# Expert FFN pipeline lengthened to a named lag, chosen-weight buffers overlaid on the row buffer, routing scratch rehomed, and the lift step moved from GpSimd to VectorE

A Trainium2 kernel in raw Bass, reviewed for correctness before it was run.

## The reference

~~~python
import numpy as np
import jax
import jax.numpy as jnp
def _softmax(x, axis=-1):
    return jax.nn.softmax(x, axis=axis)
def _gelu(x):
    return jax.nn.gelu(x, approximate=True)
def _silu(x):
    return jax.nn.silu(x)
def _sigmoid(x):
    return jax.nn.sigmoid(x)
def _layernorm(x, axis=-1, eps=1e-05):
    m = jnp.mean(x, axis=axis, keepdims=True)
    v = jnp.var(x, axis=axis, keepdims=True)
    return (x - m) / jnp.sqrt(v + eps)
def _scatter_add(tgt, idx, src, axis=0):
    return tgt.at[idx].add(src)
def _segment_sum(src, seg, n):
    return jax.ops.segment_sum(src, seg, n)
kernel_name = 'mk_recurrent_d1_jaxref_r8_79795c'
def setup_inputs(seed: int=0):
    np.random.seed(seed)
    _w = jnp.asarray
    def _L0_attn_setup():
        import jax, jax.numpy as jnp
        import numpy as np
        from math import sqrt
        D_MODEL = 128
        NUM_HEADS = 16
        D_HEAD = D_MODEL // NUM_HEADS
        THETA = 10000.0
        def _rope(x, freqs):
            xr = x[..., ::2]
            xi = x[..., 1::2]
            cos = jnp.cos(freqs)
            sin = jnp.sin(freqs)
            yr = xr * cos - xi * sin
            yi = xr * sin + xi * cos
            return jnp.stack([yr, yi], axis=-1).reshape(x.shape)
        key = jax.random.key(seed)
        k1, k2, k3 = jax.random.split(key, 3)
        X = jax.random.normal(k1, (4, 256, D_MODEL), dtype=jnp.float32)
        std_kqv = sqrt(2.0 / (D_MODEL + 3 * D_MODEL))
        W_KQV = std_kqv * jax.random.truncated_normal(k2, -3.0, 3.0, (3 * D_MODEL, D_MODEL), dtype=jnp.float32)
        std_o = sqrt(2.0 / (D_MODEL + D_MODEL))
        W_O = std_o * jax.random.truncated_normal(k3, -3.0, 3.0, (D_MODEL, D_MODEL), dtype=jnp.float32)
        return {'X': X, 'W_KQV': W_KQV, 'W_O': W_O}
    _L0_attn_in = _L0_attn_setup()
    def _L0_ffn_setup():
        import jax, jax.numpy as jnp
        import numpy as np
        B, S, D = (1, 256, 128)
        I = 256
        E = 8
        K = 2
        LIMIT = 7.0
        ALPHA = 1.702
        EPS = 1e-05
        def _swiglu(h):
            x_glu = jnp.minimum(h[..., ::2], LIMIT)
            x_lin = jnp.clip(h[..., 1::2], -LIMIT, LIMIT)
            return x_glu * jax.nn.sigmoid(ALPHA * x_glu) * (x_lin + 1.0)
        def _moe(t, gate_w, gate_b, mlp1_w, mlp1_b, mlp2_w, mlp2_b):
            T = t.shape[0]
            logits = t @ gate_w + gate_b
            top_v, top_i = jax.lax.top_k(logits, K)
            probs = jax.nn.softmax(top_v, axis=-1)
            w = jnp.zeros((T, E), t.dtype).at[jnp.arange(T)[:, None], top_i].set(probs)
            def body(acc, ew):
                w1, b1, w2, b2, we = ew
                h = _swiglu(t @ w1 + b1)
                y = h @ w2 + b2
                return (acc + we[:, None] * y, None)
            acc0 = jnp.zeros((T, t.shape[1]), t.dtype)
            acc, _ = jax.lax.scan(body, acc0, (mlp1_w, mlp1_b, mlp2_w, mlp2_b, w.T))
            return acc
        key = jax.random.key(seed)
        ks = jax.random.split(key, 4)
        s = 0.02
        return {'x': jax.random.normal(ks[0], (B, S, D), jnp.float32), 'norm_scale': jnp.ones((D,), jnp.float32), 'gate_w': jax.random.normal(ks[1], (D, E), jnp.float32) * s, 'gate_b': jnp.zeros((E,), jnp.float32), 'mlp1_w': jax.random.normal(ks[2], (E, D, 2 * I), jnp.float32) * s, 'mlp1_b': jnp.zeros((E, 2 * I), jnp.float32), 'mlp2_w': jax.random.normal(ks[3], (E, I, D), jnp.float32) * s, 'mlp2_b': jnp.zeros((E, D), jnp.float32)}
    _L0_ffn_in = _L0_ffn_setup()
    _d = {'L0_attn_X': _L0_attn_in['X'], 'L0_attn_W_KQV': _L0_attn_in['W_KQV'], 'L0_attn_W_O': _L0_attn_in['W_O'], 'L0_ffn_norm_scale': _L0_ffn_in['norm_scale'], 'L0_ffn_gate_w': _L0_ffn_in['gate_w'], 'L0_ffn_gate_b': _L0_ffn_in['gate_b'], 'L0_ffn_mlp1_w': _L0_ffn_in['mlp1_w'], 'L0_ffn_mlp1_b': _L0_ffn_in['mlp1_b'], 'L0_ffn_mlp2_w': _L0_ffn_in['mlp2_w'], 'L0_ffn_mlp2_b': _L0_ffn_in['mlp2_b']}
    _x0 = _d['L0_attn_X']
    _d['L0_attn_X'] = jax.random.normal(jax.random.fold_in(jax.random.key(seed), 1), (8, 512, 128), dtype=_x0.dtype)
    del _x0
    return _d
def reference(L0_attn_X, L0_attn_W_KQV, L0_attn_W_O, L0_ffn_norm_scale, L0_ffn_gate_w, L0_ffn_gate_b, L0_ffn_mlp1_w, L0_ffn_mlp1_b, L0_ffn_mlp2_w, L0_ffn_mlp2_b):
    def _L0_attn_ref(X, W_KQV, W_O):
        import jax, jax.numpy as jnp
        import numpy as np
        from math import sqrt
        D_MODEL = 128
        NUM_HEADS = 16
        D_HEAD = D_MODEL // NUM_HEADS
        THETA = 10000.0
        def _rope(x, freqs):
            xr = x[..., ::2]
            xi = x[..., 1::2]
            cos = jnp.cos(freqs)
            sin = jnp.sin(freqs)
            yr = xr * cos - xi * sin
            yi = xr * sin + xi * cos
            return jnp.stack([yr, yi], axis=-1).reshape(x.shape)
        B, S, D = X.shape
        H, d = (NUM_HEADS, D_HEAD)
        KQV = jnp.einsum('bsd,ed->bse', X, W_KQV)
        K, Q, V = jnp.split(KQV, [D, 2 * D], axis=-1)
        def to_heads(t):
            return t.reshape(B, S, H, d).transpose(0, 2, 1, 3)
        K, Q, V = (to_heads(K), to_heads(Q), to_heads(V))
        inv_freq = 1.0 / THETA ** (jnp.arange(0, d, 2, dtype=jnp.float32) / d)
        pos = jnp.arange(S, dtype=jnp.float32)
        freqs = pos[:, None] * inv_freq[None, :]
        Q = _rope(Q, freqs)
        K = _rope(K, freqs)
        scores = jnp.einsum('bhqd,bhkd->bhqk', Q, K) / sqrt(d)
        causal = jnp.triu(jnp.ones((S, S), dtype=bool), k=1)
        scores = jnp.where(causal, -jnp.inf, scores)
        probs = jax.nn.softmax(scores, axis=-1)
        heads = jnp.einsum('bhqk,bhkd->bhqd', probs, V)
        acts = heads.transpose(0, 2, 1, 3).reshape(B, S, D)
        return jnp.einsum('bsd,ed->bse', acts, W_O)
    def _L0_ffn_ref(x, norm_scale, gate_w, gate_b, mlp1_w, mlp1_b, mlp2_w, mlp2_b):
        import jax, jax.numpy as jnp
        import numpy as np
        B, S, D = (1, 256, 128)
        I = 256
        E = 8
        K = 2
        LIMIT = 7.0
        ALPHA = 1.702
        EPS = 1e-05
        def _swiglu(h):
            x_glu = jnp.minimum(h[..., ::2], LIMIT)
            x_lin = jnp.clip(h[..., 1::2], -LIMIT, LIMIT)
            return x_glu * jax.nn.sigmoid(ALPHA * x_glu) * (x_lin + 1.0)
        def _moe(t, gate_w, gate_b, mlp1_w, mlp1_b, mlp2_w, mlp2_b):
            T = t.shape[0]
            logits = t @ gate_w + gate_b
            top_v, top_i = jax.lax.top_k(logits, K)
            probs = jax.nn.softmax(top_v, axis=-1)
            w = jnp.zeros((T, E), t.dtype).at[jnp.arange(T)[:, None], top_i].set(probs)
            def body(acc, ew):
                w1, b1, w2, b2, we = ew
                h = _swiglu(t @ w1 + b1)
                y = h @ w2 + b2
                return (acc + we[:, None] * y, None)
            acc0 = jnp.zeros((T, t.shape[1]), t.dtype)
            acc, _ = jax.lax.scan(body, acc0, (mlp1_w, mlp1_b, mlp2_w, mlp2_b, w.T))
            return acc
        Bx, Sx, Dx = x.shape
        ms = jnp.mean(x * x, axis=-1, keepdims=True)
        t = (x * jax.lax.rsqrt(ms + EPS) * norm_scale).reshape(Bx * Sx, Dx)
        y = _moe(t, gate_w, gate_b, mlp1_w, mlp1_b, mlp2_w, mlp2_b)
        return x + y.reshape(Bx, Sx, Dx)
    x = L0_attn_X
    xn = _layernorm(x, axis=-1)
    s = _L0_attn_ref(xn, L0_attn_W_KQV, L0_attn_W_O)
    g = _silu(_L0_ffn_ref(xn, L0_ffn_norm_scale, L0_ffn_gate_w, L0_ffn_gate_b, L0_ffn_mlp1_w, L0_ffn_mlp1_b, L0_ffn_mlp2_w, L0_ffn_mlp2_b))
    x = x + s * g
    return x
_drawn_inputs = setup_inputs
def setup_inputs(seed=0):
    import zlib
    import numpy as np
    out = dict(_drawn_inputs(seed))
    spreads = {'L0_ffn_norm_scale': (1.0, 0.6),
     'L0_ffn_gate_b': (0.0, 0.8),
     'L0_ffn_mlp1_b': (0.0, 0.8),
     'L0_ffn_mlp2_b': (0.0, 0.8)}
    factors = {'L0_ffn_gate_w': 8.0, 'L0_ffn_mlp1_w': 8.0, 'L0_ffn_mlp2_w': 8.0}
    for name, (base, spread) in spreads.items():
        noise = np.random.default_rng([zlib.crc32(name.encode()), seed]).standard_normal(out[name].shape)
        drawn = base * np.exp(spread * noise) if base else spread * noise
        out[name] = jnp.asarray(drawn.astype(out[name].dtype))
    for name, factor in factors.items():
        out[name] = (out[name] * factor).astype(out[name].dtype)
    return out
~~~

## The kernel before

This version passed the check below.

Parts that the change does not touch are left out, as marked.

~~~python
from contextlib import ExitStack
import numpy as np
import concourse.bass as bass
from concourse import mybir
F32 = mybir.dt.float32
BF16 = mybir.dt.bfloat16
I32 = mybir.dt.int32
U32 = mybir.dt.uint32
ALU = mybir.AluOpType
ACT = mybir.ActivationFunctionType
AX = mybir.AxisListType
P = 128
B, S, D = 8, 512, 128
H, DH = 16, 8
E, I = 8, 256
NQ = S // P
NT = B * NQ
HG = 4
NG = H // HG
HALF = H // 2
VC = 16
LIMIT, ALPHA, EPS, THETA = 7.0, 1.702, 1e-5, 10000.0
MASKED = -1e30
K_PART = (0, 0, 0, 1, 1, 2)
Q_PART = (0, 1, 2, 0, 1, 0)
MROW = 96
PT_AT = (0, 640, 1024, 512)
PT_COLS = 1280
UNITS = 5
STEPS = UNITS * H // 2
W1_AT, W2_AT, B2_AT, B1_AT = 0, 2 * I, 2 * I + 2 * D, 2 * I + 2 * D + D // 2
W_COLS = B1_AT + 8
GLU_B, LIN_LO, LIN_HI, LIN_B = (B1_AT + 2 * n for n in range(4))
NF = (B * S * 2) // P + E
XBUF, FBUF, WBUF = 3, 3, 3
MASKED_BY_PE = (0, 6, 7)
SELECTS = 3
def every_512(head):
    return bass.AP(tensor=head.tensor, offset=head.offset, ap=[head.ap[0], [512, 3], [1, P]])
def timeline():
    at = {i: [[] for _ in range(STEPS)] for i in range(-2, B + 2)}
    def put(i, k, name, which):
        at[i + k // STEPS][k % STEPS].append((name, which))
    for b in range(B):
        i = b - 2
        q0 = 11 if i >= 0 else 1
        if b >= 2:
            put(i, q0 - 3, "xq", b)
# ... lines 49 to 74 left out
    put(-2, 6, "route", 0)
    put(-2, 8, "wload", 0)
    put(-2, 13, "rowt", 0)
    put(-2, 14, "e2", 0)
    put(-2, 15, "weigh", 0)
    put(-2, 20, "bias", 0)
    put(-1, 30, "bload", 0)
    for n in range(2 * NT):
        put(-1 if n < SCATTER_FIRST else 0, n if n < SCATTER_FIRST else (n - SCATTER_FIRST), "scatter", n)
    for n in range(NF + 2):
        i, k = 1 + n // SLOTS, (n % SLOTS) * STEPS // SLOTS
        if n < NF:
            put(i, k - 3, "xload", n)
            put(i, k - 1, "wcopy", n)
            put(i, k + 2, "H", n)
            put(i, k + 3, "tanh", n)
            put(i, k + 3, "lift", n)
            put(i, k + 4, "glu", n)
        put(i, k, "F", n)
        if n >= 2:
            put(i, k + 1, "yout", n)
    for c in range(B):
        i, k = (6, 10 * c) if c < 4 else (7, 9 * (c - 4))
        for r in range(2 * NQ):
            put(i, k + r, "gather", (c, r))
        put(i, k + 8, "cload", c)
        for m, d in enumerate((9, 10, 11, 12, 14)):
            put(i, k + d, "mix", (c, m))
        put(i, k + 13, "mtanh", c)
        late = (8 - i) * STEPS + 13 if c == B - 1 else k + 8
        put(i, late, "sload", c)
        late = late + 1 if c == B - 1 else k + 15
        put(i, late, "mix", (c, 5))
        put(i, late + 1, "mix", (c, 6))
        put(i, late + 2, "out", c)
    return at
SLOTS = 15
SCATTER_FIRST = 28
TIMELINE = timeline()
RING = ("Q", "V", "F", "H", "OT", "mT", "AT", "WO")
MIX = 7
# ... lines 116 to 125 left out
NTH, RING_USERS = ordinals()
RING_AT = {user: n for n, user in enumerate(RING_USERS)}
def steps():
    for i, ks in TIMELINE.items():
        for k, events in enumerate(ks):
            yield i, k, events
def atleast(eng, sem, n):
    if n > 0:
        eng.wait_ge(sem, n)
def build(nc, x_h, wq_h, wv_h, wo_h, cos_h, sin_h, scale_h, gate_w_h, gate_b_h, w1_h, b1_h, w2_h, b2_h, out_h):
    ctx = ExitStack()
    with ctx:
        def sb(name, shape, dt=F32):
            return ctx.enter_context(nc.sbuf_tensor(name, shape, dt))
        def sem(name):
            return ctx.enter_context(nc.semaphore(name))
        weights = sb("weights", [P, E, W_COLS])
        chosen = sb("chosen", [P, WBUF, W_COLS])
        w1, b1 = weights[:, :, W1_AT:W1_AT + 2 * I], weights[:, :, B1_AT:B1_AT + 4]
        b2 = weights[:, :, B2_AT:B1_AT].bitcast(BF16)
        wq, wv, wo = sb("wq", [P, 4 * P]), sb("wv", [P, D]), sb("wo", [P, D])
        cos, sin = sb("cos", [P, S]), sb("sin", [P, S])
        xall = sb("xall", [P, NT, D])
        qs = [sb(f"qs{n}", [P, H, S], BF16) for n in range(2)]
        ks = [sb(f"ks{n}", [P, H, S], BF16) for n in range(2)]
        probs = sb("probs", [P, 2, HG, PT_COLS])
        vs = sb("vs", [P, NQ, H, VC])
        o_sb, acts, actsT = (sb(n, [P, S]) for n in ("o_sb", "acts", "actsT"))
        s_sb = acts
        qk = sb("qk", [P, 2, S])
        qk_sin = sb("qk_sin", [P, 2, S])
        parts = sb("parts", [P, 2, 3, S], BF16)
        xp = sb("xp", [P, S])
        xs = sb("xs", [P, XBUF, D])
        slot = sb("slot", [P, FBUF, 2 * P])
        glu, lin, tanh_g = (sb(n, [P, 2, I]) for n in ("glu", "lin", "tanh_g"))
        hid = lin
        rowmax = sb("rowmax", [P, NQ, H])
        msplit = sb("msplit", [P, 2, NQ, 3, HALF], BF16)
        mrest = sb("mrest", [P, NQ, HALF])
        mT = sb("mT", [3 * HALF, 2, S], BF16)
        recip = sb("recip", [P, NQ, HG])
        ident, identb = sb("ident", [P, P]), sb("identb", [P, P], BF16)
        mask2 = sb("mask2", [P, 2, P], BF16)
        ones3 = sb("ones3", [P, P], BF16)
        ltri, onesb = sb("ltri", [P, P], BF16), sb("onesb", [P, P], BF16)
        scale, gate = sb("scale", [P, 1]), sb("gate", [P, E])
        gate_b = sb("gate_b", [P, E])
        stats, mv = o_sb[:, 256:256 + NT * 6].rearrange("p (t s) -> p t s", s=6), sb("mv", [P, NT, 2])
        rs, rr, rt = sb("rs", [P, NT]), sb("rr", [P, NT]), sb("rt", [P, NT])
        sq, va = sb("sq", [P, NT]), sb("va", [P, NT])
        b2_parts, b2_raw = sb("b2_parts", [P, 3, E * D // P], BF16), sb("b2_raw", [P, E * D // P])
        wts = sb("wts", [P, 2, NT])
        index = sb("index", [P, 2, NT], U32)
        expert = sb("expert", [1, NF], I32)
        bank = ctx.enter_context(nc.psum_tensor("bank", [P, 8, 512], F32))
        ST_BANK, S_BANK, PV_BANK, RING_BANK = (0, 1), (2, 3), 4, (5, 6, 7)
        LOGIT_BANK, RANK_BANK = S_BANK
        X_AT, Y_AT = slice(0, P), slice(P, 2 * P)
        NE = NT * E
        lg, oh1, oh2, sc1, sc2, posb = (t[:, n, :] for t in (glu, lin, tanh_g) for n in range(2))
        tot, inc, cmpj = (actsT[:, 0:NE], actsT[:, NE:2 * NE], acts[:, 0:NE])
        cbf = acts[:, NE:NE + NE // 2].bitcast(BF16)
        small = chosen[:, 0, :]
        desc, jot, onef, v1, v2, nte, cn, e2, p1, idf = (small[:, NT * n:NT * (n + 1)] for n in range(10))
        desc = desc[:, 0:E]
        tio = small[:, NT * 10:NT * 10 + NF]
        ecmp = chosen[:, 1, 0:NF * E]
        esum, start8 = o_sb[:, 0:NF], o_sb[:, P:P + E]
        xnT = probs[:, 0, :, :].rearrange("p a b -> p (a b)")
        zero = probs[:, 1, 0:2, :].rearrange("p a b -> p (a b)")[:, 0:NF * D // 4]
        def cbuf(n):
            return xall[:, NQ * n:NQ * (n + 1), :]
        y_in = [[cbuf(0), cbuf(1)], [cbuf(2), cbuf(3)]]
        x_c, xn_c, s_c, t_c = cbuf(4), cbuf(5), cbuf(6), cbuf(7)
        def dram(name, shape, dt=F32):
            return nc.dram_tensor(name, shape, dt).ap()
# ... lines 203 to 221 left out
        selected, pv_done, o_copied, acts_done = (sem(n) for n in ("selected", "pv_done", "o_copied", "acts_done"))
        recip_done, pv_zeroed = sem("recip_done"), sem("pv_zeroed")
        split_done, m_written = sem("split_done"), [sem(f"m_written{n}") for n in range(2)]
        m_in = [sem(f"m_in{n}") for n in range(2)]
        stack_in = [[sem(f"stack{par}_in{half}") for half in range(2)] for par in range(2)]
        xq_in, xv_in = sem("xq_in"), sem("xv_in")
        roped, qk_sum, hi_done, rest_done, mid_done, low_done, parts_out = (sem(n) for n in (
            "roped", "qk_sum", "hi_done", "rest_done", "mid_done", "low_done", "parts_out"))
        ready = {n: sem(f"{n}_ready") for n in RING}
        mT_copied, v_copied, aT_copied, s_copied, s_out = (sem(n) for n in (
            "mT_copied", "v_copied", "aT_copied", "s_copied", "s_out"))
        xs_in = [sem(f"xs_in{n}") for n in range(XBUF)]
        y_out = [sem(f"y_out{n}") for n in range(FBUF)]
        slot_copied, halves_read, tanh_done, prod_done, hid_done, lin_biased = (sem(n) for n in (
            "slot_copied", "halves_read", "tanh_done", "prod_done", "hid_done", "lin_biased"))
        c_in, s_in, mix_step, mix_tanh, out_done = (sem(n) for n in ("c_in", "s_in", "mix_step", "mix_tanh", "out_done"))
        gathered = [sem("gathered0"), sem("gathered1")]
        reader = {"Q": (roped, 1), "V": (v_copied, 1), "F": (slot_copied, 1), "H": (halves_read, 2),
                  "OT": (acts_done, 1), "mT": (mT_copied, 1), "AT": (aT_copied, 1), "WO": (s_copied, 1)}
        def ring_bank(user):
            return bank[:, RING_BANK[RING_AT[user] % 3], :]
        def st_units(b, k):
            return b * STEPS + k + 1
        block = ctx.enter_context(nc.Block())
        @block.sync
        def _(sp):
# ... lines 248 to 251 left out
            for b in range(B):
                sp.dma_start(xall[:, NQ * b:NQ * (b + 1), :], x_rows[b]).then_inc(x_in[b], 16)
            for dst, src in ((wq[:, :], wq_h), (scale[:, :], scale_h), (gate[:, :], gate_w_h), (cos[:, :], cos_h),
                             (sin[:, :], sin_h),
                             (gate_b[:, :], gate_b_h.partition_broadcast(P).rearrange("p a e -> p (a e)")),
                             (wv[:, :], wv_h), (wo[:, :], wo_h), (b1, b1_h.rearrange("p (e n) -> p e n", e=E)), (b2_raw[:, :], b2_h)):
                sp.dma_start(dst, src).then_inc(small_in, 16)
            for b in range(B):
                sp.wait_ge(rows_ready, NQ * (b + 1))
                sp.dma_start(xn_rows[b], xall[:, NQ * b:NQ * (b + 1), :]).then_inc(xn_out, 16)
            for b in range(B):
                sp.wait_ge(xnT_copied, b + 1)
# ... lines 264 to 268 left out
            for i, k, events in steps():
                for name, a in events:
                    if name == "xv":
                        if a == 0:
                            sp.wait_ge(xnT_out, 16 * B)
                        sp.wait_ge(ready["Q"], NTH["Q", (min(a + 1, B - 1), 3)])
                        sp.dma_start(xp[:, :], xnT_d[:, a * S:(a + 1) * S]).then_inc(xv_in, 16)
                    elif name == "xq":
                        sp.wait_ge(ready["V"], NTH["V", a - 2])
                        sp.dma_start(xp[:, :], xnT_d[:, a * S:(a + 1) * S]).then_inc(xq_in, 16)
                    elif name == "mout":
# ... lines 280 to 317 left out
                        sp.wait_ge(stacks_made, STACK_SETS)
                        sp.dma_start(b2[0:3, :, :], b2_d.rearrange("c (e n) -> c e n", e=E)).then_inc(bias_in, 16)
                    elif name == "xload":
                        if a == 0:
                            sp.wait_ge(scattered, 16 * 2 * NT)
                        atleast(sp, ready["F"], a - XBUF + 1)
                        sp.dma_start(xs[:, a % XBUF, :], sorted_d[a * P:(a + 1) * P, :]).then_inc(xs_in[a % XBUF], 16)
                    elif name == "yout":
                        sp.wait_ge(slot_copied, a + 1)
                        sp.dma_start(y_d[(a - 2) * P:(a - 1) * P, :], slot[:, a % FBUF, Y_AT]).then_inc(y_out[a % FBUF], 16)
                    elif name == "WO":
                        sp.wait_ge(s_copied, a + 1)
                        sp.dma_start(s_rows[a], s_sb[:, :].rearrange("p (t d) -> p t d", t=NQ)).then_inc(s_out, 16)
                    elif name == "cload":
                        atleast(sp, mix_step, MIX * a)
                        sp.dma_start(x_c, x_rows[a]).then_inc(c_in, 16)
                        sp.dma_start(xn_c, xn_rows[a]).then_inc(c_in, 16)
                    elif name == "sload":
                        atleast(sp, mix_step, MIX * a)
                        sp.wait_ge(s_out, 16 * (a + 1))
                        sp.dma_start(s_c, s_rows[a]).then_inc(s_in, 16)
# ... lines 339 to 343 left out
            for s in range(FBUF):
                sp.wait_ge(y_out[s], 16 * NF // FBUF)
        @block.gpsimd
        def _(pool):
            n_made = [0]
            def made(ins):
                n_made[0] += 1
                ins.then_inc(consts_made, 1)
                return n_made[0]
            nc.gpsimd.memset(ident[:, :], 0.0).then_inc(ident_made, 1)
            pool.wait_ge(ident_made, 1)
            nc.gpsimd.affine_select(out=ident[:, :], in_=ident[:, :], compare_op=ALU.not_equal, fill=1.0,
                                    base=0, pattern=[[-1, P]], channel_multiplier=1).then_inc(ident_made, 1)
            nc.gpsimd.memset(zero, 0.0).then_inc(zeroed, 1)
            made(nc.gpsimd.memset(mask2[:, :, :], 0.0))
            made(nc.gpsimd.memset(ltri[:, :], 1.0))
            made(nc.gpsimd.memset(onesb[:, :], 1.0))
            b = made(nc.gpsimd.memset(ones3[:, :], 0.0))
            pool.wait_ge(consts_made, b)
            b = made(nc.gpsimd.memset(ones3[0:3, :], 1.0))
            pool.wait_ge(consts_made, b)
            made(nc.gpsimd.affine_select(out=mask2[:, :, :], in_=mask2[:, :, :], compare_op=ALU.is_ge, fill=MASKED,
                                         base=0, pattern=[[0, 2], [-1, P]], channel_multiplier=1))
            made(nc.gpsimd.affine_select(out=ltri[:, :], in_=ltri[:, :], compare_op=ALU.is_gt, fill=0.0,
                                         base=0, pattern=[[1, P]], channel_multiplier=-1))
            pool.wait_ge(ident_made, 2)
            made(nc.gpsimd.tensor_copy(identb[:, :], ident[:, :]))
            made(nc.gpsimd.iota(desc, pattern=[[-1, E]], base=E, channel_multiplier=0, allow_small_or_imprecise_dtypes=True))
# ... lines 372 to 375 left out
            for n, t in enumerate(ks + qs):
                nc.gpsimd.memset(t[:, :, :].bitcast(F32), 0.0).then_inc(stacks_made, 1)
            nc.gpsimd.memset(vs[:, :, :, :], 0.0).then_inc(stacks_made, 1)
            nc.gpsimd.memset(weights[:, :, B2_AT:B1_AT], 0.0).then_inc(stacks_made, 1)
            pool.wait_ge(stacks_made, 6)
            for t in ks:
                nc.gpsimd.memset(t[MROW:P, :, :], 1.0).then_inc(stacks_made, 1)
            pool.wait_ge(stacks_made, 8)
            nc.gpsimd.memset(vs[:, :, :, DH:DH + 1], 1.0).then_inc(stacks_made, 1)
            assert STACK_SETS == 9
            for i, k, events in steps():
                for name, a in events:
                    if name == "sel":
                        b, j = a
                        pool.wait_ge(exp_done, st_units(b, UNITS * (j + 1) - 1))
                        h0 = 2 * j % HG
                        heads = probs[:, j // 2 % 2, h0:h0 + 2, :]
                        for blk in (every_512(heads[:, 0, :]), every_512(heads[:, 1, :]), heads[:, :, PT_AT[1]:PT_AT[1] + P]):
                            nc.gpsimd.affine_select(out=blk, in_=blk, compare_op=ALU.is_ge, fill=0.0, base=0,
                                                    pattern=[[0, blk.shape[1]], [1, P]],
                                                    channel_multiplier=-1).then_inc(selected, 1)
                    elif name == "sum":
                        pool.wait_ge(roped, NTH["Q", (a, 3)])
                        nc.gpsimd.tensor_tensor(qk[:, :, :], qk[:, :, :], qk_sin[:, :, :], ALU.add).then_inc(qk_sum, 1)
                    elif name == "rest":
                        pool.wait_ge(hi_done, NTH["hi", a])
                        nc.gpsimd.tensor_tensor(qk[:, :, :], qk[:, :, :], parts[:, :, 0, :], ALU.subtract).then_inc(rest_done, 1)
                    elif name == "low":
                        pool.wait_ge(mid_done, NTH["mid", a])
                        nc.gpsimd.tensor_tensor(parts[:, :, 2, :], qk[:, :, :], parts[:, :, 1, :], ALU.subtract).then_inc(low_done, 1)
                    elif name == "lift":
                        pool.wait_ge(halves_read, 2 * (a + 1))
                        for c in range(2):
                            at = slice(P * c, P * (c + 1))
                            nc.gpsimd.tensor_scalar(lin[:, a % 2, at], lin[:, a % 2, at],
                                                    chosen[:, a % WBUF, LIN_B + c:LIN_B + c + 1], None,
                                                    ALU.add).then_inc(lin_biased, 1)
                        pool.wait_ge(lin_biased, 2 * (a + 1))
                        nc.gpsimd.tensor_tensor(lin[:, a % 2, :], lin[:, a % 2, :], glu[:, a % 2, :], ALU.mult).then_inc(prod_done, 1)
                    elif name == "scatter":
                        if a == 0:
                            pool.wait_ge(routed, 1)
                            pool.wait_ge(rows_scaled, NT)
                            pool.wait_ge(zero_rows, 64)
                        s, t = a % 2, a // 2
                        nc.gpsimd.indirect_dma_start(
                            out=sorted_d, out_offset=bass.IndirectOffsetOnAxis(ap=index[:, s, t:t + 1], axis=0),
                            in_=xall[:, t, :], in_offset=None).then_inc(scattered, 16)
                    elif name == "gather":
                        c, r = a
                        if c == 0 and r == 0:
                            pool.wait_ge(scattered, 16 * 2 * NT)
                            for s in range(FBUF):
                                pool.wait_ge(y_out[s], 16 * NF // FBUF)
                        if r == 0 and c >= 2:
                            pool.wait_ge(mix_step, MIX * (c - 1))
                        s, t = r // NQ, r % NQ
                        nc.gpsimd.indirect_dma_start(
# ... lines 434 to 437 left out
        def _(act):
            act.wait_ge(r_dve, R_VAR)
            nc.scalar.activation(sq[:, :], va[:, :], ACT.Sqrt).then_inc(sq_done, 1)
            for b in range(B):
                act.wait_ge(xnT_ready, b + 1)
                nc.scalar.copy(xnT[:, b * S:(b + 1) * S], bank[:, b % 4, :]).then_inc(xnT_copied, 1)
                if b == 3:
                    act.wait_ge(r_dve, R_MS)
                    nc.scalar.activation(sq[:, :], va[:, :], ACT.Sqrt).then_inc(sq_done, 1)
            def exponentials(b, k):
# ... lines 448 to 460 left out
                else:
                    lo = 512 * (u % 2)
                    dst = pt[:, h0 + u // 2, lo:lo + 512]
                nc.scalar.activation(dst, src, ACT.Exp, scale=float(DH) ** -0.5).then_inc(exp_done, 1)
            for i, k, events in steps():
                if 0 <= i < B:
                    exponentials(i, k)
                for name, a in events:
# ... lines 469 to 473 left out
                    elif name == "V":
                        act.wait_ge(ready["V"], NTH["V", a])
                        if a == 0:
                            act.wait_ge(stacks_made, STACK_SETS)
# ... lines 478 to 481 left out
                    elif name == "mT":
                        b, f = a
                        act.wait_ge(ready["mT"], NTH["mT", a])
                        atleast(act, m_written[f], 16 * b)
                        nc.scalar.copy(mT[:, f, :], ring_bank((name, a))[0:3 * HALF, 0:256].bitcast(BF16)).then_inc(mT_copied, 1)
# ... lines 487 to 493 left out
                    elif name == "e2":
                        act.wait_ge(r_dve, R_TOP)
                        nc.scalar.activation(e2, e2, ACT.Exp).then_inc(e2_done, 1)
                    elif name == "AT":
                        act.wait_ge(ready["AT"], NTH["AT", a])
                        atleast(act, ready["WO"], a)
                        nc.scalar.copy(actsT[:, :], ring_bank((name, a))).then_inc(aT_copied, 1)
                    elif name == "WO":
                        act.wait_ge(ready["WO"], NTH["WO", a])
                        nc.scalar.copy(s_sb[:, :], ring_bank((name, a))).then_inc(s_copied, 1)
                    elif name == "wcopy":
                        if a == 0:
                            act.wait_ge(routed, 1)
                            act.wait_ge(weights_made, 1)
                            act.wait_ge(bias_in, 16)
                        atleast(act, ready["F"], a)
                        e = act.value_load(expert[0:1, a:a + 1], min_val=0, max_val=E - 1)
                        src = weights[:, :, :].rearrange("p e n -> p (e n)")[:, bass.ds(e * W_COLS, W_COLS)]
                        nc.scalar.copy(chosen[:, a % WBUF, :], src).then_inc(weights_chosen, 1)
                    elif name == "F":
                        act.wait_ge(ready["F"], a + 1)
                        if a - FBUF >= 2:
                            act.wait_ge(y_out[a % FBUF], 16 * youts(a - FBUF))
                        cols = slot_columns(a)
                        nc.scalar.copy(slot[:, a % FBUF, cols], ring_bank((name, a))[:, cols]).then_inc(slot_copied, 1)
                    elif name == "tanh":
                        act.wait_ge(halves_read, 2 * a + 1)
                        atleast(act, hid_done, a - 1)
                        nc.scalar.activation(tanh_g[:, a % 2, :], glu[:, a % 2, :], ACT.Tanh, scale=ALPHA / 2).then_inc(tanh_done, 1)
                    elif name == "mtanh":
                        act.wait_ge(mix_step, MIX * a + 4)
                        nc.scalar.activation(y_in[a % 2][1], y_in[a % 2][0], ACT.Tanh, scale=0.5).then_inc(mix_tanh, 1)
        @block.vector
        def _(dve):
            n_r = [0]
            def link(ins):
                n_r[0] += 1
                ins.then_inc(r_dve, 1)
                dve.wait_ge(r_dve, n_r[0])
            v = nc.vector
            for t in range(NT):
# ... lines 535 to 577 left out
            def route():
# ... lines 579 to 610 left out
                link(v.tensor_reduce(esum[0:1, :], e_cmp, AX.X, ALU.add))
                v.tensor_scalar(expert[:, :], esum[0:1, :], float(E - 1), None, ALU.min).then_inc(routed, 1)
            def row_maxima(b, k):
                u, j = k % UNITS, k // UNITS
# ... lines 615 to 625 left out
            for i, k, events in steps():
                if -1 <= i < B - 1:
                    row_maxima(i + 1, k)
                for name, a in events:
                    if name == "msplit":
# ... lines 631 to 633 left out
                        if b > 0:
                            dve.wait_ge(ready["mT"], NTH["mT", (b - 1, f)])
                        mx = rowmax[:, :, f * HALF:(f + 1) * HALF]
                        nm = msplit[:, f, :, :, :]
                        v.tensor_scalar(nm[:, :, 0, :], mx, -1.0, None, ALU.mult).then_inc(split_done, 1)
                        dve.wait_ge(split_done, done + 1)
                        v.scalar_tensor_tensor(mrest[:, :, :], mx, -1.0, nm[:, :, 0, :], ALU.mult, ALU.subtract).then_inc(split_done, 1)
# ... lines 641 to 646 left out
                    elif name == "rowt":
                        dve.wait_ge(xn_out, 16 * B)
                        dve.wait_ge(xnT_ready, B)
                        for t in range(NT):
                            v.tensor_scalar(xall[:, t, :], xall[:, t, :], rr[:, t:t + 1], None, ALU.mult).then_inc(rows_scaled, 1)
                    elif name == "weigh":
                        dve.wait_ge(e2_done, 1)
# ... lines 654 to 669 left out
                    elif name == "Q":
                        b, c = a
                        dve.wait_ge(ready["Q"], NTH["Q", a])
                        if c == 0:
                            atleast(dve, low_done, b)
                        dst, tab = ((qk, cos), (qk_sin, sin))[c % 2]
                        v.tensor_tensor(dst[:, c // 2, :], ring_bank((name, a)), tab[:, :], ALU.mult).then_inc(roped, 1)
                    elif name == "H":
                        src = ring_bank((name, a))
                        w = chosen[:, a % WBUF, :]
                        dve.wait_ge(ready["H"], a + 1)
                        for c in range(2):
                            ins = v.tensor_scalar(glu[:, a % 2, P * c:P * (c + 1)], src[:, P * c:P * (c + 1)],
                                                  w[:, GLU_B + c:GLU_B + c + 1], LIMIT, ALU.add, ALU.min)
                        ins.then_inc(halves_read, 1)
                        for c in range(2):
                            ins = v.tensor_scalar(lin[:, a % 2, P * c:P * (c + 1)], src[:, I + P * c:I + P * (c + 1)],
                                                  w[:, LIN_LO + c:LIN_LO + c + 1], w[:, LIN_HI + c:LIN_HI + c + 1],
                                                  ALU.max, ALU.min)
                        ins.then_inc(halves_read, 1)
                    elif name == "glu":
                        dve.wait_ge(tanh_done, a + 1)
                        dve.wait_ge(prod_done, a + 1)
                        v.scalar_tensor_tensor(hid[:, a % 2, :], tanh_g[:, a % 2, :], 1.0, lin[:, a % 2, :],
                                               ALU.add, ALU.mult).then_inc(hid_done, 1)
                    elif name == "OT":
                        b, g = a
                        dve.wait_ge(ready["OT"], NTH["OT", a])
                        o4 = ring_bank((name, a)).rearrange("p (t c r) -> p t c r", t=NQ, c=HG)
                        v.reciprocal(recip[:, :, :], o4[:, :, :, DH]).then_inc(recip_done, 1)
                        dve.wait_ge(recip_done, NTH["OT", a])
                        atleast(dve, s_out, 16 * b)
                        dst = acts[:, :].rearrange("p (t g c d) -> p t g c d", t=NQ, g=NG, c=HG)[:, :, g, :, :]
                        v.tensor_tensor(dst, o4[:, :, :, 0:DH], recip[:, :, :].unsqueeze(3).to_broadcast([P, NQ, HG, DH]),
# ... lines 704 to 729 left out
        def _(pe):
# ... lines 731 to 738 left out
            def score_keys_by_queries(b, k):
# ... lines 740 to 753 left out
                if by_pe:
                    if u == 4:
                        dst = out.rearrange("p (h k q) -> p h k q", h=2, k=2)[:, :, 0, :]
                    else:
                        dst = out[:, 0:P * len(todo)].rearrange("p (k q) -> p k q", q=P)
                    eye = identb[:, :].unsqueeze(1).to_broadcast([P, len(todo), P])
                    ins = nc.tensor.matmul(dst, mask2[:, 0, :], eye, start=False, stop=True, skip_group_check=True)
                ins.then_inc(st_ready, 1)
            def score_queries_by_keys(b, k):
                u, j, par = k % UNITS, k // UNITS, b % 2
                ha, hb = 2 * j, 2 * j + 1
                if k in (0, STEPS // 2):
                    pe.wait_ge(stack_in[b % 2][k // (STEPS // 2)], STACK_LOADS * 16 * (b // 2 + 1))
                if b == 0 and k == 0:
                    pe.wait_ge(r_dve, R_RANKS)
                atleast(pe, max_done, st_units(b, k) - 2)
                out = bank[:, S_BANK[k % 2], :]
                todo = {0: ((ha, 3, 0),), 1: ((ha, 2, 0), (ha, 0, 384)), 2: ((hb, 3, 0),), 3: ((hb, 2, 0), (hb, 0, 384)),
                        4: ((ha, 1, 0), (hb, 1, 256))}[u]
                for n, (h, qt, col) in enumerate(todo):
                    w = P * (qt + 1)
                    nc.tensor.matmul(out[:, col:col + w], qs[par][0:MROW, h, P * qt:P * (qt + 1)],
                                     ks[par][0:MROW, h, 0:w], start=(n == 0), stop=False, skip_group_check=True)
                if u == 4:
# ... lines 778 to 780 left out
                else:
                    dst, m = out[:, 384:512], mask2[:, 0, :]
                nc.tensor.matmul(dst, identb[:, :], m, start=False, stop=True, skip_group_check=True).then_inc(s_ready, 1)
            for i, k, events in steps():
                if 0 <= i < B:
# ... lines 786 to 788 left out
                for name, a in events:
                    if name == "logits":
                        pe.wait_ge(xnT_copied, B)
                        pe.wait_ge(r_dve, R_GATE)
                        for t in range(NT):
                            ins = nc.tensor.matmul(bank[:, LOGIT_BANK, E * t:E * (t + 1)], xnT[:, P * t:P * (t + 1)], gate[:, :],
                                                   start=True, stop=True)
                        ins.then_inc(logits_ready, 1)
                    elif name == "rank":
                        pe.wait_ge(r_dve, R_CNT)
                        nc.tensor.matmul(bank[:, RANK_BANK, 0:NE], ltri[:, :], cbf, start=True, stop=True)
                        nc.tensor.matmul(bank[:, RANK_BANK, NE:2 * NE], onesb[:, :], cbf, start=True, stop=True).then_inc(ranks_ready, 1)
                    elif name == "pv":
                        b, g, kt = a
# ... lines 803 to 849 left out
                    elif name == "AT":
                        pe.wait_ge(acts_done, NTH["OT", (a, NG - 1)])
                        for t in range(NQ):
                            ins = nc.tensor.transpose(dst[:, P * t:P * (t + 1)], acts[:, P * t:P * (t + 1)], ident[:, :])
                    elif name == "WO":
                        pe.wait_ge(aT_copied, a + 1)
                        for t in range(NQ):
                            ins = nc.tensor.matmul(dst[:, P * t:P * (t + 1)], actsT[:, P * t:P * (t + 1)], wo[:, :], start=True, stop=True)
                    elif name == "F":
                        if a == 0:
                            pe.wait_ge(weights_chosen, 1)
                        if a >= 2:
                            pe.wait_ge(hid_done, a - 1)
                            w = chosen[:, (a - 2) % WBUF, :]
                            for c in range(2):
                                nc.tensor.matmul(dst[:, Y_AT], hid[:, a % 2, P * c:P * (c + 1)],
                                                 w[:, W2_AT + D * c:W2_AT + D * (c + 1)], start=(c == 0), stop=False)
                            ins = nc.tensor.matmul(dst[:, Y_AT], ones3[:, :], w[:, B2_AT:B1_AT].bitcast(BF16), start=False, stop=True)
                        if a < NF:
                            pe.wait_ge(xs_in[a % XBUF], 16 * (a // XBUF + 1))
                            ins = nc.tensor.transpose(dst[:, X_AT], xs[:, a % XBUF, :], ident[:, :])
                    elif name == "H":
                        pe.wait_ge(slot_copied, a + 1)
                        pe.wait_ge(weights_chosen, a + 1)
                        w = chosen[:, a % WBUF, :]
                        for c in range(2 * I // P):
                            ins = nc.tensor.matmul(dst[:, P * c:P * (c + 1)], w[:, P * c:P * (c + 1)], slot[:, a % FBUF, X_AT],
                                                   start=True, stop=True)
                    ins.then_inc(ready[name], 1)
SMALL_LOADS, STACK_LOADS = 10, 9
CONSTS, STACK_SETS = 12, 9
R_VAR, R_MS, R_GATE, R_CNT, R_TOP, R_RANKS = 3, 11, 12, 31, 32, 40
def slot_columns(n):
    return slice(0 if n < NF else P, P if n < 2 else 2 * P)
def youts(n):
    return len(range(n, 1, -FBUF))
def rope_tables():
    inv = (1.0 / np.float32(THETA) ** (np.arange(0, DH, 2, dtype=np.float32) / np.float32(DH))).astype(np.float32)
    f = np.arange(S, dtype=np.float32)[None, :] * inv[:, None]
    cos, sin = np.cos(f.astype(np.float64)), np.sin(f.astype(np.float64))
    cos = np.repeat(cos, 2, axis=0)
    sin = np.stack([-sin, sin], axis=1).reshape(DH, S)
    return tuple(np.ascontiguousarray(np.repeat(t, H, axis=0).astype(np.float32)) for t in (cos, sin))
def kernel(L0_attn_X, L0_attn_W_KQV, L0_attn_W_O, L0_ffn_norm_scale, L0_ffn_gate_w, L0_ffn_gate_b,
           L0_ffn_mlp1_w, L0_ffn_mlp1_b, L0_ffn_mlp2_w, L0_ffn_mlp2_b):
# ... lines 895 to 914 left out
    aps = [nc.dram_tensor("in_" + n, a.shape, mybir.dt.from_np(a.dtype), kind="ExternalInput").ap() for n, a in arrays.items()]
    out = nc.dram_tensor("out", (B * S, D), F32, kind="ExternalOutput").ap()
# ... lines 917 to 920 left out
~~~

## The change

The distance between transposing a block of sorted rows and producing its second-layer output becomes `LAG = 3` instead of 2, so each block's bias, tanh and gating chain has one more slot to finish. The activation buffers grow to `HBUF = 3` and the chosen-weight buffers to `WBUF = 4`. To pay for them, `chosen` becomes a view of `xall`, which is idle between the scatter and the final mix. The routing scratch moves into `slot` and `probs`. The two-step GpSimd lift becomes one fused `scalar_tensor_tensor` per half on VectorE.

~~~diff
--- before.py
+++ after.py
@@ -31,9 +31,10 @@
 W1_AT, W2_AT, B2_AT, B1_AT = 0, 2 * I, 2 * I + 2 * D, 2 * I + 2 * D + D // 2
 W_COLS = B1_AT + 8
 GLU_B, LIN_LO, LIN_HI, LIN_B = (B1_AT + 2 * n for n in range(4))
 NF = (B * S * 2) // P + E
-XBUF, FBUF, WBUF = 3, 3, 3
+LAG = 3
+XBUF, FBUF, HBUF, WBUF = 3, 3, LAG, LAG + 1
 MASKED_BY_PE = (0, 6, 7)
 SELECTS = 3
 def every_512(head):
     return bass.AP(tensor=head.tensor, offset=head.offset, ap=[head.ap[0], [512, 3], [1, P]])
@@ -80,9 +81,9 @@
     put(-2, 20, "bias", 0)
     put(-1, 30, "bload", 0)
     for n in range(2 * NT):
         put(-1 if n < SCATTER_FIRST else 0, n if n < SCATTER_FIRST else (n - SCATTER_FIRST), "scatter", n)
-    for n in range(NF + 2):
+    for n in range(NF + LAG):
         i, k = 1 + n // SLOTS, (n % SLOTS) * STEPS // SLOTS
         if n < NF:
             put(i, k - 3, "xload", n)
             put(i, k - 1, "wcopy", n)
@@ -90,9 +91,9 @@
             put(i, k + 3, "tanh", n)
             put(i, k + 3, "lift", n)
             put(i, k + 4, "glu", n)
         put(i, k, "F", n)
-        if n >= 2:
+        if n >= LAG:
             put(i, k + 1, "yout", n)
     for c in range(B):
         i, k = (6, 10 * c) if c < 4 else (7, 9 * (c - 4))
         for r in range(2 * NQ):
@@ -138,15 +139,15 @@
         def sb(name, shape, dt=F32):
             return ctx.enter_context(nc.sbuf_tensor(name, shape, dt))
         def sem(name):
             return ctx.enter_context(nc.semaphore(name))
+        xall = sb("xall", [P, NT, D])
         weights = sb("weights", [P, E, W_COLS])
-        chosen = sb("chosen", [P, WBUF, W_COLS])
+        chosen = xall[:, :, :].rearrange("p t d -> p (t d)")[:, 0:WBUF * W_COLS].rearrange("p (n c) -> p n c", n=WBUF)
         w1, b1 = weights[:, :, W1_AT:W1_AT + 2 * I], weights[:, :, B1_AT:B1_AT + 4]
         b2 = weights[:, :, B2_AT:B1_AT].bitcast(BF16)
         wq, wv, wo = sb("wq", [P, 4 * P]), sb("wv", [P, D]), sb("wo", [P, D])
         cos, sin = sb("cos", [P, S]), sb("sin", [P, S])
-        xall = sb("xall", [P, NT, D])
         qs = [sb(f"qs{n}", [P, H, S], BF16) for n in range(2)]
         ks = [sb(f"ks{n}", [P, H, S], BF16) for n in range(2)]
         probs = sb("probs", [P, 2, HG, PT_COLS])
         vs = sb("vs", [P, NQ, H, VC])
@@ -157,9 +158,9 @@
         parts = sb("parts", [P, 2, 3, S], BF16)
         xp = sb("xp", [P, S])
         xs = sb("xs", [P, XBUF, D])
         slot = sb("slot", [P, FBUF, 2 * P])
-        glu, lin, tanh_g = (sb(n, [P, 2, I]) for n in ("glu", "lin", "tanh_g"))
+        glu, lin, tanh_g = (sb(n, [P, HBUF, I]) for n in ("glu", "lin", "tanh_g"))
         hid = lin
         rowmax = sb("rowmax", [P, NQ, H])
         msplit = sb("msplit", [P, 2, NQ, 3, HALF], BF16)
         mrest = sb("mrest", [P, NQ, HALF])
@@ -185,13 +186,13 @@
         NE = NT * E
         lg, oh1, oh2, sc1, sc2, posb = (t[:, n, :] for t in (glu, lin, tanh_g) for n in range(2))
         tot, inc, cmpj = (actsT[:, 0:NE], actsT[:, NE:2 * NE], acts[:, 0:NE])
         cbf = acts[:, NE:NE + NE // 2].bitcast(BF16)
-        small = chosen[:, 0, :]
+        small = slot[:, :, :].rearrange("p a b -> p (a b)")
         desc, jot, onef, v1, v2, nte, cn, e2, p1, idf = (small[:, NT * n:NT * (n + 1)] for n in range(10))
         desc = desc[:, 0:E]
         tio = small[:, NT * 10:NT * 10 + NF]
-        ecmp = chosen[:, 1, 0:NF * E]
+        ecmp = probs[:, 1, 2, 0:NF * E]
         esum, start8 = o_sb[:, 0:NF], o_sb[:, P:P + E]
         xnT = probs[:, 0, :, :].rearrange("p a b -> p (a b)")
         zero = probs[:, 1, 0:2, :].rearrange("p a b -> p (a b)")[:, 0:NF * D // 4]
         def cbuf(n):
@@ -231,10 +232,10 @@
         mT_copied, v_copied, aT_copied, s_copied, s_out = (sem(n) for n in (
             "mT_copied", "v_copied", "aT_copied", "s_copied", "s_out"))
         xs_in = [sem(f"xs_in{n}") for n in range(XBUF)]
         y_out = [sem(f"y_out{n}") for n in range(FBUF)]
-        slot_copied, halves_read, tanh_done, prod_done, hid_done, lin_biased = (sem(n) for n in (
-            "slot_copied", "halves_read", "tanh_done", "prod_done", "hid_done", "lin_biased"))
+        slot_copied, halves_read, tanh_done, prod_done, hid_done = (sem(n) for n in (
+            "slot_copied", "halves_read", "tanh_done", "prod_done", "hid_done"))
         c_in, s_in, mix_step, mix_tanh, out_done = (sem(n) for n in ("c_in", "s_in", "mix_step", "mix_tanh", "out_done"))
         gathered = [sem("gathered0"), sem("gathered1")]
         reader = {"Q": (roped, 1), "V": (v_copied, 1), "F": (slot_copied, 1), "H": (halves_read, 2),
                   "OT": (acts_done, 1), "mT": (mT_copied, 1), "AT": (aT_copied, 1), "WO": (s_copied, 1)}
@@ -323,9 +324,9 @@
                         atleast(sp, ready["F"], a - XBUF + 1)
                         sp.dma_start(xs[:, a % XBUF, :], sorted_d[a * P:(a + 1) * P, :]).then_inc(xs_in[a % XBUF], 16)
                     elif name == "yout":
                         sp.wait_ge(slot_copied, a + 1)
-                        sp.dma_start(y_d[(a - 2) * P:(a - 1) * P, :], slot[:, a % FBUF, Y_AT]).then_inc(y_out[a % FBUF], 16)
+                        sp.dma_start(y_d[(a - LAG) * P:(a - LAG + 1) * P, :], slot[:, a % FBUF, Y_AT]).then_inc(y_out[a % FBUF], 16)
                     elif name == "WO":
                         sp.wait_ge(s_copied, a + 1)
                         sp.dma_start(s_rows[a], s_sb[:, :].rearrange("p (t d) -> p t d", t=NQ)).then_inc(s_out, 16)
                     elif name == "cload":
@@ -402,17 +403,8 @@
                         nc.gpsimd.tensor_tensor(qk[:, :, :], qk[:, :, :], parts[:, :, 0, :], ALU.subtract).then_inc(rest_done, 1)
                     elif name == "low":
                         pool.wait_ge(mid_done, NTH["mid", a])
                         nc.gpsimd.tensor_tensor(parts[:, :, 2, :], qk[:, :, :], parts[:, :, 1, :], ALU.subtract).then_inc(low_done, 1)
-                    elif name == "lift":
-                        pool.wait_ge(halves_read, 2 * (a + 1))
-                        for c in range(2):
-                            at = slice(P * c, P * (c + 1))
-                            nc.gpsimd.tensor_scalar(lin[:, a % 2, at], lin[:, a % 2, at],
-                                                    chosen[:, a % WBUF, LIN_B + c:LIN_B + c + 1], None,
-                                                    ALU.add).then_inc(lin_biased, 1)
-                        pool.wait_ge(lin_biased, 2 * (a + 1))
-                        nc.gpsimd.tensor_tensor(lin[:, a % 2, :], lin[:, a % 2, :], glu[:, a % 2, :], ALU.mult).then_inc(prod_done, 1)
                     elif name == "scatter":
                         if a == 0:
                             pool.wait_ge(routed, 1)
                             pool.wait_ge(rows_scaled, NT)
@@ -505,22 +497,24 @@
                         if a == 0:
                             act.wait_ge(routed, 1)
                             act.wait_ge(weights_made, 1)
                             act.wait_ge(bias_in, 16)
-                        atleast(act, ready["F"], a)
+                            act.wait_ge(scattered, 16 * 2 * NT)
+                        if a >= WBUF:
+                            act.wait_ge(ready["F"], a)
                         e = act.value_load(expert[0:1, a:a + 1], min_val=0, max_val=E - 1)
                         src = weights[:, :, :].rearrange("p e n -> p (e n)")[:, bass.ds(e * W_COLS, W_COLS)]
                         nc.scalar.copy(chosen[:, a % WBUF, :], src).then_inc(weights_chosen, 1)
                     elif name == "F":
                         act.wait_ge(ready["F"], a + 1)
-                        if a - FBUF >= 2:
+                        if a - FBUF >= LAG:
                             act.wait_ge(y_out[a % FBUF], 16 * youts(a - FBUF))
                         cols = slot_columns(a)
                         nc.scalar.copy(slot[:, a % FBUF, cols], ring_bank((name, a))[:, cols]).then_inc(slot_copied, 1)
                     elif name == "tanh":
                         act.wait_ge(halves_read, 2 * a + 1)
-                        atleast(act, hid_done, a - 1)
-                        nc.scalar.activation(tanh_g[:, a % 2, :], glu[:, a % 2, :], ACT.Tanh, scale=ALPHA / 2).then_inc(tanh_done, 1)
+                        atleast(act, hid_done, a - HBUF + 1)
+                        nc.scalar.activation(tanh_g[:, a % HBUF, :], glu[:, a % HBUF, :], ACT.Tanh, scale=ALPHA / 2).then_inc(tanh_done, 1)
                     elif name == "mtanh":
                         act.wait_ge(mix_step, MIX * a + 4)
                         nc.scalar.activation(y_in[a % 2][1], y_in[a % 2][0], ACT.Tanh, scale=0.5).then_inc(mix_tanh, 1)
         @block.vector
@@ -678,20 +672,28 @@
                         src = ring_bank((name, a))
                         w = chosen[:, a % WBUF, :]
                         dve.wait_ge(ready["H"], a + 1)
                         for c in range(2):
-                            ins = v.tensor_scalar(glu[:, a % 2, P * c:P * (c + 1)], src[:, P * c:P * (c + 1)],
+                            ins = v.tensor_scalar(glu[:, a % HBUF, P * c:P * (c + 1)], src[:, P * c:P * (c + 1)],
                                                   w[:, GLU_B + c:GLU_B + c + 1], LIMIT, ALU.add, ALU.min)
                         ins.then_inc(halves_read, 1)
                         for c in range(2):
-                            ins = v.tensor_scalar(lin[:, a % 2, P * c:P * (c + 1)], src[:, I + P * c:I + P * (c + 1)],
+                            ins = v.tensor_scalar(lin[:, a % HBUF, P * c:P * (c + 1)], src[:, I + P * c:I + P * (c + 1)],
                                                   w[:, LIN_LO + c:LIN_LO + c + 1], w[:, LIN_HI + c:LIN_HI + c + 1],
                                                   ALU.max, ALU.min)
                         ins.then_inc(halves_read, 1)
+                    elif name == "lift":
+                        dve.wait_ge(halves_read, 2 * (a + 1))
+                        for c in range(2):
+                            at = slice(P * c, P * (c + 1))
+                            ins = v.scalar_tensor_tensor(lin[:, a % HBUF, at], lin[:, a % HBUF, at],
+                                                                 chosen[:, a % WBUF, LIN_B + c:LIN_B + c + 1], glu[:, a % HBUF, at],
+                                                                 ALU.add, ALU.mult)
+                        ins.then_inc(prod_done, 1)
                     elif name == "glu":
                         dve.wait_ge(tanh_done, a + 1)
                         dve.wait_ge(prod_done, a + 1)
-                        v.scalar_tensor_tensor(hid[:, a % 2, :], tanh_g[:, a % 2, :], 1.0, lin[:, a % 2, :],
+                        v.scalar_tensor_tensor(hid[:, a % HBUF, :], tanh_g[:, a % HBUF, :], 1.0, lin[:, a % HBUF, :],
                                                ALU.add, ALU.mult).then_inc(hid_done, 1)
                     elif name == "OT":
                         b, g = a
                         dve.wait_ge(ready["OT"], NTH["OT", a])
@@ -764,9 +766,9 @@
                 ha, hb = 2 * j, 2 * j + 1
                 if k in (0, STEPS // 2):
                     pe.wait_ge(stack_in[b % 2][k // (STEPS // 2)], STACK_LOADS * 16 * (b // 2 + 1))
                 if b == 0 and k == 0:
-                    pe.wait_ge(r_dve, R_RANKS)
+                    pe.wait_ge(routed, 1)
                 atleast(pe, max_done, st_units(b, k) - 2)
                 out = bank[:, S_BANK[k % 2], :]
                 todo = {0: ((ha, 3, 0),), 1: ((ha, 2, 0), (ha, 0, 384)), 2: ((hb, 3, 0),), 3: ((hb, 2, 0), (hb, 0, 384)),
                         4: ((ha, 1, 0), (hb, 1, 256))}[u]
@@ -857,13 +859,13 @@
                             ins = nc.tensor.matmul(dst[:, P * t:P * (t + 1)], actsT[:, P * t:P * (t + 1)], wo[:, :], start=True, stop=True)
                     elif name == "F":
                         if a == 0:
                             pe.wait_ge(weights_chosen, 1)
-                        if a >= 2:
-                            pe.wait_ge(hid_done, a - 1)
-                            w = chosen[:, (a - 2) % WBUF, :]
+                        if a >= LAG:
+                            pe.wait_ge(hid_done, a - LAG + 1)
+                            w = chosen[:, (a - LAG) % WBUF, :]
                             for c in range(2):
-                                nc.tensor.matmul(dst[:, Y_AT], hid[:, a % 2, P * c:P * (c + 1)],
+                                nc.tensor.matmul(dst[:, Y_AT], hid[:, a % HBUF, P * c:P * (c + 1)],
                                                  w[:, W2_AT + D * c:W2_AT + D * (c + 1)], start=(c == 0), stop=False)
                             ins = nc.tensor.matmul(dst[:, Y_AT], ones3[:, :], w[:, B2_AT:B1_AT].bitcast(BF16), start=False, stop=True)
                         if a < NF:
                             pe.wait_ge(xs_in[a % XBUF], 16 * (a // XBUF + 1))
@@ -879,11 +881,11 @@
 SMALL_LOADS, STACK_LOADS = 10, 9
 CONSTS, STACK_SETS = 12, 9
 R_VAR, R_MS, R_GATE, R_CNT, R_TOP, R_RANKS = 3, 11, 12, 31, 32, 40
 def slot_columns(n):
-    return slice(0 if n < NF else P, P if n < 2 else 2 * P)
+    return slice(0 if n < NF else P, P if n < LAG else 2 * P)
 def youts(n):
-    return len(range(n, 1, -FBUF))
+    return len(range(n, LAG - 1, -FBUF))
 def rope_tables():
     inv = (1.0 / np.float32(THETA) ** (np.arange(0, DH, 2, dtype=np.float32) / np.float32(DH))).astype(np.float32)
     f = np.arange(S, dtype=np.float32)[None, :] * inv[:, None]
     cos, sin = np.cos(f.astype(np.float64)), np.sin(f.astype(np.float64))
~~~

## The check

The check is the build for the chip, then a run in the instruction-level simulator with its race detector on. The run must end, and the outputs must be finite and agree with the reference within bounds. The ways it can end:

A. it passes
B. a data race: two accesses to the same memory (SBUF, PSUM or DRAM) that nothing orders, a PSUM bank conflict among them
C. a semaphore race: a wait that different increments can meet, or an increment or clear that is not ordered with a wait and can change what the wait sees
D. deadlock or hang: instructions wait on each other for ever, whether the build finds the cycle, the simulator stops, or the run times out
E. NaN or inf turns up in an output or on the way
F. wrong values: finite, but they differ from the reference by more than the check allows
G. a read of memory that was never written or still holds another tile's data, or an access out of bounds
H. the build refuses the kernel: no space, an operand or instruction that the hardware rules do not allow, or a check of the builder such as low-precision accumulation
I. the chip stops the program with an error

## The review, before the run

**`chosen` over `xall`.** `W_COLS` is 840, so `WBUF * W_COLS` is 3360 of 4096 columns. The first writer is wcopy 0 on ScalarE at step (0, 39), behind the new `act.wait_ge(scattered, 16 * 2 * NT)`.
- All 64 scatters have then read their rows. The scatters waited for `rows_scaled`, and `rowt` waited for `xn_out` and `xnT_ready`. No earlier reader of `xall` is left.
- wcopy 1 to 3 follow on the same engine and need no further wait.
- No cycle is visible. The last scatter is issued at (0, 35), and GpSimd has lost its lift waits.

**Return of `xall` to the mix.** `NF + LAG` is 75, exactly five slots of 15, so F 74 is at (5, 37) and its yout at (5, 38).
- The gathers wait for every `y_out` at 384. Youts 3 to 74 give 24 per semaphore.
- cload 0 has no mix wait of its own. However, sync has already passed `sp.wait_ge(slot_copied, a + 1)` with a = 74. That implies F 74 on TensorE, hence `hid_done` 72 and every VectorE and ScalarE use of `chosen`.
- sload comes later on the same queue.

**`chosen` rotation.** wcopy a overwrites block a-4, whose last reader is F a-1. `act.wait_ge(ready["F"], a)` covers exactly that. F a-1 waited for `hid_done` a-3, so H and lift of block a-4 are also finished.

**`glu`, `lin`, `tanh_g` with three buffers.**
- F a reads `hid[:, a % HBUF]`, and (a-3) % 3 equals a % 3.
- H a overwrites `lin` only after `ready["H"]` a+1, which TensorE raises after F a.
- H a overwrites `glu` after VectorE's own glu a-3, which waited for tanh a-3.
- tanh a waits for `hid_done` a-2, so the old `tanh_g` has been read.

**Lift on VectorE.** It waits for both halves with `dve.wait_ge(halves_read, 2 * (a + 1))`. It computes (lin + b) * glu in place, the same formula as before. Only the second half increments `prod_done`, but VectorE is in order, and H already signals this way. All operands start at partition 0. `lin_biased` has no user left in the code shown.

**`slot` and yout.** `youts(3)` is 1 and `youts(6)` is 2. ScalarE waits before rewriting from a = 6, so one store per semaphore is in flight. H a-3 precedes F a on TensorE, which covers the X half. `slot_columns` gives X only for n < 3 and Y only from 72. Row block a-3 goes to `y_d`, matching the weights used.

**Routing scratch in `slot`.** It needs 392 of 768 columns. F 0 is the first overwrite, later on ScalarE than wcopy 0, which still waits for `routed`, `weights_made` and `bias_in`. Those waits protected the old place.

**`ecmp` in `probs[:, 1, 2, 0:576]`.** It does not meet `zero`, which uses heads 0 and 1, or `xnT`, which uses group 0. The first exponential there is batch 0, pair 3. TensorE now waits for `routed` before any score for batch 0, and ScalarE needs its `st_ready`. `routed` follows the linked reduction that reads `ecmp`. It also follows the rank reads, so banks 2 and 3 stay protected after `R_RANKS` is dropped. Route runs at (-2, 6) and the wait is at (-1, 0), so no cycle appears.

**Space and numerics.** SBUF loses 10080 bytes per partition and gains 3072. The arithmetic order is unchanged except for the fused add and multiply. The first two buffers of `glu`, `lin` and `tanh_g` keep their routing aliases at 256 columns.

**Least trusted place.** The overlay of `chosen` on `xall` deserves the least trust, then the `ecmp` move, because parts of route and weigh are not shown. Every visible access is ordered.

Chances: A 86%, B 6%, C 1%, D 3%, E 1%, F 1%, G 1%, H 1%, I 0%.

Forecast: A

## The result

The version passed the check.

## Which parts matter

Each of these was run through the same check:

- the change without its part at lines 193 to 327 (from `ecmp = chosen[:, 1, 0:NF * E]`) of the kernel before: was refused by the build ("IndexError: slice (Some(9216), Some(9344), None) for dimension 0 is out of range [0, 9216] for [9216, 128] /   line 919, in kernel: build(nc, *aps, out) /   line 247, in build: @block.sync")
- the change without its part at lines 693 to 885 (from `v.scalar_tensor_tensor(hid[:, a % 2, :], tanh_g[:, a % 2, :], 1.0, lin`) of the kernel before: failed with a data race ("RaceCondition: Single-core race (core 0) / WRITE(lin) without proper synchronization with prior op READ(lin) which is PE instruction #570, but this WRITE is only synchronized with PE instructions through #569. / Prior Instruction I-7210 :  PE Matmult wait:S[hid_done]>=3 out=[dt.float32@bank_set+3200:[[4096, 128], [1, 128]]] in=[dt.float32@xall_set+2192:[[4096, 128], [1, 128]], dt.float32@lin_set:[[768, 128], [1, 128]]] start_tensor_calc=True stop_tensor_calc=False tile_size=(128, 128) tile_position=(0, 0) ")

## Why

The version passed, and two runs with a part left out bear on why.

**Store rows.** `NF` is 72, so `y_d` has 9216 rows, and `yout` now runs for a = 3 to 74. The new `y_d[(a - LAG) * P:(a - LAG + 1) * P, :]` covers exactly 0 to 9216. With the old line kept, a = 74 gives 9216 to 9344, the slice the build refused. That left-out part also held the `ecmp` move and the semaphore list. The build stopped on the row index, so the run says nothing about `ecmp`.

**`lin`/`hid` rotation.** H on VectorE writes `lin[:, a % HBUF, ...]` after `dve.wait_ge(ready["H"], a + 1)`. On TensorE, F a comes before H a and reads `hid[:, a % HBUF, ...]`, the same buffer. The wait for H's matmuls therefore also covers the last read of the old data.

The second run kept the new H and lift but restored the old glu and F, among other lines. The named matmul waits for `hid_done` 3, which is a - 1 for F 4. Its weights lie at 2192 = 2 * 840 + 512, block 2 of `chosen`, and it reads buffer 0 of `lin`.

H 3 falls on step 10 and so does F 4, later in that step's list, so F 4's first matmul directly follows H 3's last. That fits #569 and #570. The unordered write fits H 3 into `lin[:, 0, :]`, because `ready["H"]` of block 3 fires before F 4. The message as printed does not show the writing instruction. In the passing version F 3, not F 4, holds buffer 0 at that point, and it precedes H 3.

**`chosen` rotation.** `wcopy` a replaces block a - 4, last read by F a - 1. `act.wait_ge(ready["F"], a)` covers that. `WBUF = LAG` would place block a - 3 there, which F a still has to read; not run.

**`chosen` over `xall`.** It occupies 3360 of 4096 columns. wcopy 0 comes at step (0, 39), after `act.wait_ge(scattered, 16 * 2 * NT)`, when all 64 scatters have read their rows. Without that line ScalarE could overwrite rows a scatter still needs; not run.

At the other end the gathers wait for `y_out` at 384 on each of three semaphores, and cload 0 at (6, 8) follows yout 74's `slot_copied` wait at (5, 38) on the sync engine. That means F 74 and the last gating are finished.

**`ecmp` in `probs` and the score banks.** `ecmp` sits in group 1, head 2, first overwritten by the exponentials of batch 0, pair 3. `pe.wait_ge(routed, 1)` precedes every score of batch 0, and `routed` follows the linked reduction that reads `ecmp`. The old `R_RANKS` wait named a count reached in routing code that is left out above. The second run restored that wait with `ecmp` in its new place, and the race it reported is on `lin`, not on `ecmp`.

**Lift.** `dve.wait_ge(halves_read, 2 * (a + 1))` precedes the fused add and multiply, and glu waits for `prod_done`.

The runs do not test the `scattered` wait, the `routed` wait, the scratch in `slot` or `youts` one by one. The second run's part included the `routed` wait, `slot_columns` and `youts`, but the reported race is on `lin`. For these the support is the pass and the reading of the code.

## On a chip

The pass shows no timing, so whether the longer lag and the move of lift to VectorE save time is open. The Trainium skill's page "SBUF — State Buffer" says a VectorE instruction with two SBUF inputs contends with a GpSimd instruction that reads SBUF, and the new lift has two such inputs while GpSimd still runs `tensor_tensor` work. A run on a chip is not shown.

## The review in hindsight

The forecast of A was right. The deciding step was pairing each rotated buffer with its last reader. The sentence "H a overwrites `lin` only after `ready["H"]` a+1, which TensorE raises after F a" is the ordering that no longer covers the reader in the second run: with the old F and glu kept, a write to `lin` races with the read in F 4.

The review also tied the rows to the lag ("Row block a-3 goes to `y_d`, matching the weights used"), the relation the first run breaks. It did not work out that a kept `a - 2` would run past row 9216.

It ranked the overlay on `xall` and the `ecmp` move as least trusted. The two runs stopped on the store rows and on `lin`, so that ranking remains untested. No step in it is contradicted.

## What to carry to other kernels

When a pipeline's lag becomes a constant, carry it through every index that depends on it: the buffer modulus of each writer and reader, the semaphore count of each wait, and the row that each trip stores. Stages left at the old lag and modulus raced in the run shown, and one store left at the old offset ran past its tensor. For each rotated buffer, name the last reader on each engine and check that the writer's wait cannot be met before that read has completed.
